# A change to a kernel

A Trainium2 kernel in raw Bass. Each change is traced through the code before it is run; then its result is given, and at the end why.

## The inputs

From the reference program:

~~~python
kernel_name = 'mk_conv_attn_hybrid_d4_conv_nchw256_r2_aa7cbd'
~~~

The reference program's inputs, by name, type and shape:

~~~text
x: float32 [4, 128, 32, 32]
L0_conv_gn_gamma: float32 [128]
L0_conv_gn_beta: float32 [128]
L0_conv_qkv_w: float32 [384, 128]
L0_conv_qkv_b: float32 [384]
L0_conv_proj_w: float32 [128, 128]
L0_conv_proj_b: float32 [128]
L1_conv_w_out: float32 [128, 128]
L1_conv_b_out: float32 [128]
L2_attn_w_qkv: float32 [128, 768]
L2_attn_w_out: float32 [256, 128]
L2_attn_b_out: float32 [128]
L2_ffn_Wr: float32 [128, 8]
L2_ffn_br: float32 [8]
L2_ffn_W1: float32 [8, 128, 128]
L2_ffn_b1: float32 [8, 128]
L2_ffn_g1: float32 [8, 128]
L2_ffn_be1: float32 [8, 128]
L2_ffn_m1: float32 [8, 128]
L2_ffn_v1: float32 [8, 128]
L2_ffn_W2: float32 [8, 128, 128]
L2_ffn_b2: float32 [8, 128]
L2_ffn_g2: float32 [8, 128]
L2_ffn_be2: float32 [8, 128]
L2_ffn_m2: float32 [8, 128]
L2_ffn_v2: float32 [8, 128]
L2_ffn_Wo: float32 [8, 128, 128]
L2_ffn_bo: float32 [8, 128]
L3_attn_g_in_w: float32 [384, 128]
L3_attn_g_in_b: float32 [384]
L3_attn_g_out_w: float32 [128, 128]
L3_attn_g_out_b: float32 [128]
L3_attn_t_in_w: float32 [384, 128]
L3_attn_t_in_b: float32 [384]
L3_attn_t_out_w: float32 [128, 128]
L3_attn_t_out_b: float32 [128]
L3_attn_fus_w1: float32 [256, 256]
L3_attn_fus_b1: float32 [256]
L3_attn_fus_w2: float32 [128, 256]
L3_attn_fus_b2: float32 [128]
L3_attn_ffn_w1: float32 [256, 128]
L3_attn_ffn_b1: float32 [256]
L3_attn_ffn_w2: float32 [128, 256]
L3_attn_ffn_b2: float32 [128]
L3_attn_gn_g: float32 [128]
L3_attn_gn_b: float32 [128]
L3_attn_fn_g: float32 [128]
L3_attn_fn_b: float32 [128]
L3_ffn_W_gat: float32 [128, 16]
L3_ffn_att_src: float32 [4, 4]
L3_ffn_att_dst: float32 [4, 4]
L3_ffn_b_gat: float32 [16]
L3_ffn_ln_gamma: float32 [16]
L3_ffn_ln_beta: float32 [16]
L3_ffn_W1: float32 [4, 128, 256]
L3_ffn_b1: float32 [4, 256]
L3_ffn_W2: float32 [4, 256, 128]
L3_ffn_b2: float32 [4, 128]
L3_ffn_edge_index: int32 [2, 524288]
~~~

## The kernel

This version passes the check below. Parts that the changes do not touch are left out, as marked.

~~~python
import itertools
from contextlib import ExitStack, contextmanager
import concourse.bass as bass
from concourse import mybir
F32 = mybir.dt.float32
BF16 = mybir.dt.bfloat16
I32 = mybir.dt.int32
ALU = mybir.AluOpType
ACT = mybir.ActivationFunctionType
AX = mybir.AxisListType
P = 128
B, IMG = 4, 32
N = IMG * IMG
# ... lines 14 to 16 left out
BANK = 512
NC2 = N // BANK
# ... lines 19 to 62 left out
        self.engine, self.sem, self.count = engine, sem, 0
# ... lines 64 to 74 left out
    def wait(self, engine, b, count=None):
# ... lines 76 to 106 left out
def product_pass(nc, ps, n, product, evacuate, by="ad"):
    ring = ps.shape[1]
    with stage(nc, "product_ready", "off_by_act", "off_by_dve") as (block, ready, by_act, by_dve):
# ... lines 110 to 128 left out
def turn_tiles(nc, ps, ident, pairs, combine=None):
# ... lines 130 to 133 left out
    def evacuate(on_act, i, bank):
# ... lines 135 to 138 left out
        if on_act:
            return nc.scalar.copy(out, in_)
# ... lines 141 to 143 left out
def make_constants(nc, k, link, first):
# ... lines 145 to 147 left out
    def same_group(t, size, value):
        link(nc.gpsimd.memset(t[:], value))
        n = P // size
        if t.shape[1] == n:
            low, high, view = [[-size, n]], [[size, n]], t[:]
        else:
            low, high = [[-size, n], [0, size]], [[size, n], [0, size]]
            view = t[:].rearrange("p (n s) -> p n s", s=size)
        select(view, 0, low, 0.0, ALU.is_ge)
        link(nc.gpsimd.affine_select(out=view, in_=view, compare_op=ALU.is_ge, fill=0.0,
                                     base=size - 1, pattern=high, channel_multiplier=-1))
# ... lines 159 to 168 left out
    for t, d, shifts in ((k.place16, 16, 13), (k.place32, 32, 5)):
        link(nc.gpsimd.memset(t[:], 0.0))
        H = P // d
        same_group(t[:, (shifts - 1) * H:shifts * H], d, 1.0)
# ... lines 173 to 192 left out
def begin(nc, k, w, parts, pad):
    with ExitStack() as c:
# ... lines 195 to 199 left out
        ps = c.enter_context(psum(nc, "ps_w", [P, 6, BANK], F32))
# ... lines 201 to 203 left out
        rows += [(C_MOE + E1 * i, w[f"L2_ffn_{n}"]) for i, n in enumerate("b1 g1 be1 m1 v1 b2 g2 be2 m2 v2".split())]
# ... lines 205 to 241 left out
        order = [0, None] + list(range(1, len(groups)))
        (block, cleared, image_in, pressing_in, rows_in, loaded, made, listed, turned, off, v_cleared, chained, scaled,
         *opening_signals) = c.enter_context(stage(
             nc, "cleared", "image_in", "pressing_in", "rows_in", "loaded", "made", "listed", "turned", "off", "v_cleared",
             "chained", "scaled", *Opening.SIGNALS))
# ... lines 247 to 272 left out
        def _(pe):
            def turn(i):
                j = order[i]
# ... lines 276 to 289 left out
            for i in range(2, len(order)):
                turn(i)
        def carry_turned(i):
            j = order[i]
# ... lines 294 to 327 left out
        def _(dve):
            link = linker(dve, chained)
# ... lines 330 to 340 left out
            for i in range(2, len(order)):
                carry_off(i)
            dve.wait_ge(off, len(order))
# ... lines 344 to 365 left out
def group_norm(nc, k, x, out, mean_matrix, gamma, beta):
    with ExitStack() as c:
        stats = c.enter_context(sbuf(nc, "gn_stats", [P, NC2, 6], F32))
        s = c.enter_context(sbuf(nc, "gn_s", [P, 8], F32))
        ps = c.enter_context(psum(nc, "gn_ps", [P, BANK], F32))
        block, chained, ready, averaged, rooted = c.enter_context(stage(nc, "chained", "moments", "averaged", "rooted"))
        @block.vector
        def _(dve):
            link = linker(dve, chained)
# ... lines 375 to 391 left out
            in_ = x.rearrange("p (h w) -> p h w", w=IMG) if len(out.shape) == 3 else x
# ... lines 393 to 401 left out
def layer_norm(nc, k, x, out, gamma=None, beta=None, ps=None, turned=None):
    with ExitStack() as c:
        stats = c.enter_context(sbuf(nc, "ln_stats", [P, NT, 6], F32))
        s = c.enter_context(sbuf(nc, "ln_s", [P, NT, 2], F32))
        block, chained, collected, ready, rooted, normed, half_ready, turned_ready, off = c.enter_context(stage(
            nc, "chained", "collected", "variance", "rooted", "normed", "half_ready", "turned_ready", "off"))
        HALF = NT // 2
        @block.vector
        def _(dve):
            link = linker(dve, chained)
# ... lines 412 to 421 left out
            if gamma is not None:
                for u in range(2):
                    dve.wait_ge(normed, HALF * (u + 1))
                    half = out[:, HALF * u:HALF * (u + 1)]
                    link(nc.vector.tensor_tensor(half, half, gamma.unsqueeze(1).broadcast_to([P, HALF, P]), ALU.mult))
                    nc.vector.tensor_tensor(half, half, beta.unsqueeze(1).broadcast_to([P, HALF, P]),
                                            ALU.add).then_inc(half_ready, 1)
            if turned is not None:
                dve.wait_ge(turned_ready, 2)
                nc.vector.tensor_copy(chunk(turned, 1), ps[:, 1]).then_inc(off, 1)
        @block.scalar
        def _(act):
            act.wait_ge(ready, NT)
            nc.scalar.activation(s[:, :, 1], s[:, :, 1], ACT.Sqrt, bias=k.eps[:, 0:1]).then_inc(rooted, 1)
            if turned is not None:
                act.wait_ge(turned_ready, 1)
                nc.scalar.copy(chunk(turned, 0), ps[:, 0]).then_inc(off, 1)
        if turned is not None:
            @block.tensor
            def _(pe):
                for u in range(2):
                    if gamma is not None:
                        pe.wait_ge(half_ready, u + 1)
                    for t in range(HALF):
                        if gamma is None:
                            pe.wait_ge(normed, HALF * u + t + 1)
                        last = nc.tensor.transpose(ps[:, u, t * P:(t + 1) * P], out[:, HALF * u + t, :], k.ident[:])
                    last.then_inc(turned_ready, 1)
# ... lines 450 to 455 left out
def start_stacks(queue, k, hd, j):
    queue.wait_ge(k.parted, 32)
    for slot, blocks in enumerate(STACKS[hd]):
        for r, part in enumerate(blocks[j]):
# ... lines 460 to 462 left out
            queue.dma_start(slots, source).then_inc(k.stacked[j], 16)
# ... lines 464 to 467 left out
def dense_attention(nc, k, hd, o_cm, bias, w_out, finish, beside=None):
# ... lines 469 to 485 left out
    def tiles(lo, hi):
        return [("s", h, t, n) for h, t in (divmod(r, NT) for r in range(lo, min(hi, heads * NT))) for n in range(NC2)]
# ... lines 488 to 495 left out
    order = {"s": {}, "r": {}}
    for i, item in enumerate(items):
        order[item[0]][i] = len(order[item[0]])
    RING = 3
    with ExitStack() as c:
# ... lines 501 to 510 left out
        (block, ring_ready, reduced, rows_off, chained, parts_ready, st_ready, probs_ready, mixed_ready,
         off_by_act, off_by_dve, moved_even, moved_odd, normed, biased, projected, finished, edges_loaded, edges_linked,
         edges_coded, edges_chained, edges_folded, edges_stored) = c.enter_context(stage(
             nc, "ring_ready", "reduced", "rows_off", "chained", "parts_ready", "st_ready", "probs_ready",
# ... lines 515 to 517 left out
        moved = (moved_even, moved_odd)
# ... lines 519 to 524 left out
        def _(pe):
            def bank_free(i):
                if i >= RING:
                    kind = items[i - RING][0]
                    pe.wait_ge(reduced if kind == "s" else rows_off, order[kind][i - RING] + 1)
# ... lines 530 to 599 left out
        def _(act):
            def rows(h):
                for i in rows_of[h]:
                    n = items[i][2]
                    act.wait_ge(ring_ready, i + 1)
                    nc.scalar.copy(k.stacks[STACK:STACK + 3, 0, per * h + per - 1, n * BANK:(n + 1) * BANK],
                                   ring[STACK:STACK + 3, i % RING, :]).then_inc(rows_off, 1)
            def carry_off(g):
                act.wait_ge(mixed_ready, (ends[g] + 1) // visit)
                if share > 1:
                    if g >= 2:
                        act.wait_ge(moved[g % 2], 16 * MOVES * (g // 2))
                    nc.scalar.copy(raw[:, g % 2], O[:]).then_inc(off_by_act, 1)
                else:
                    for n in range(NC2):
                        nc.scalar.copy(rows_of_group(o_cm, g, n),
# ... lines 616 to 633 left out
        def _(dve):
            link = linker(dve, chained)
# ... lines 636 to 673 left out
            else:
                for both in moved:
# ... lines 676 to 684 left out
        if beside is not None:
            @block.gpsimd
            def _(pool):
                beside.split(pool, edges_loaded, edges_linked, edges_coded)
# ... lines 689 to 692 left out
        if share > 1:
            @block.sync
            def _(sp):
                for g in range(groups):
                    sp.wait_ge(off_by_act, g + 1)
                    for n in range(NC2):
                        for j in range(share):
                            at, to = width * (NC2 * j + n), hd * (share * g + j)
                            for half, x in enumerate((o_cm, den)):
                                sp.dma_start(x[to:to + hd, n * BANK:(n + 1) * BANK],
                                             raw[at + half * hd:at + (half + 1) * hd, g % 2, :]).then_inc(moved[g % 2], 16)
# ... lines 704 to 706 left out
class Opening:
# ... lines 708 to 713 left out
        self.ps = c.enter_context(psum(nc, "op_ps", [P, 2, BANK], F32))
    def signals(self, moments, averaged, rooted, normed, ready, off, rounded, rest, split):
        self.moments, self.averaged, self.rooted, self.normed = moments, averaged, rooted, normed
        self.ready, self.off, self.rounded, self.rest, self.split = ready, off, rounded, rest, split
# ... lines 718 to 742 left out
        nc, k, bank = self.nc, self.k, self.ps[:, i % 2]
# ... lines 744 to 754 left out
        nc, k, bank = self.nc, self.k, self.ps[:, i % 2]
# ... lines 756 to 758 left out
            affine(nc, True, chunk(self.qk[:, i // 2], i % 2), bank, scale, bias).then_inc(self.off, 1)
        else:
            t = 4 * (i - 4)
            affine(nc, True, k.v_ext[:, t:t + 4, :, 0:32], bank.rearrange("p (t h d) -> p t h d", t=4, d=32)).then_inc(self.off, 1)
    def round(self, act, j, part):
        if part == 0:
            act.wait_ge(self.off, 2 * (j + 1))
        else:
            act.wait_ge(self.rest, j + 1)
        self.nc.scalar.copy(self.parts[:, j, part], self.qk[:, j]).then_inc(self.rounded, 1)
    def subtract(self, queue, engine):
        qk, parts = self.qk, self.parts
        for j in range(2):
            queue.wait_ge(self.rounded, j + 1)
            engine.tensor_tensor(qk[:, j], qk[:, j], parts[:, j, 0], ALU.subtract).then_inc(self.rest, 1)
        for j in range(2):
            queue.wait_ge(self.rounded, 2 + j + 1)
            engine.tensor_tensor(parts[:, j, 2], qk[:, j], parts[:, j, 1], ALU.subtract).then_inc(self.split, 1)
    def store(self, sp):
        for j in range(2):
# ... lines 779 to 784 stand in the diff
    first = K // 2 if mirrored else 0
    order = list(range(first, K)) + list(range(first - 1, -1, -1))
    n_a = K - first
    rows_a, rows_b = n_a * H, first * H
    groups = K // SPREAD
    GR = SPREAD * H
    HALF = NT // 2
    SLOTS_OF_PROD = 4 if mirrored else 2
    TILE = 32
    in_tile = TILE // H
    sequence = [j for i in range(min(in_tile, n_a)) for j in range(i, n_a, in_tile)]
    together = 2 if mirrored else 1
    with ExitStack() as c:
        parts = c.enter_context(sbuf(nc, "loc_parts", [P, NT, groups, 3 * GR], BF16))
        att_t = c.enter_context(sbuf(nc, "loc_att_t", [3 * GR, groups, N], BF16))
        with ExitStack() as c2:
            att = c2.enter_context(sbuf(nc, "loc_att", [P, NT, KH], F32))
            small = c2.enter_context(sbuf(nc, "loc_small", [P, 2, NT, H], F32))
            prod = c2.enter_context(sbuf(nc, "loc_prod", [P, SLOTS_OF_PROD, N], F32))
            in_rows = c2.enter_context(sbuf(nc, "loc_rows", [rows_a, N], F32))
            if mirrored:
                R = IMG + 4
                padded = c2.enter_context(sbuf(nc, "loc_padded", [rows_a, R, R], F32))
                moved = c2.enter_context(sbuf(nc, "loc_moved", [rows_b, IMG, R], F32))
                in_rows_b = c2.enter_context(sbuf(nc, "loc_rows_b", [rows_b, N], F32))
# ... lines 810 to 822 stand in the diff
                return ps[:, g - NT // 2].bitcast(BF16)
            def carry_att(engine, on_act, g):
                engine.wait_ge(att_turned, g + 1)
                in_, o_ = att_bank(g)[0:3 * GR, :], att_t[:, g]
                (nc.scalar.copy(o_, in_) if on_act else nc.vector.tensor_copy(o_, in_)).then_inc(att_off, 1)
            def half(x, u):
                return x[:, HALF * u:HALF * (u + 1)]
            def grouped(u):
                return half(att, u).rearrange("p t (g r) -> p (t g) r", r=GR)
            def part(i, u):
                return half(parts, u)[:, :, :, i * GR:(i + 1) * GR].rearrange("p t g r -> p (t g) r")
            @block.tensor
            def _(pe):
                place_at = (place.shape[1] // H // 2) * H
                for i0 in range(0, n_a, together):
                    pair = sequence[i0:i0 + together]
                    pe.wait_ge(product_ready, NC2 * (i0 + len(pair)))
                    for n in range(NC2):
                        for i, j in enumerate(pair, i0):
                            tile, row = divmod(j, in_tile)
                            tile_rows = min(TILE, rows_a - TILE * tile)
                            last = nc.tensor.matmul(
                                ps[TILE * tile:TILE * tile + tile_rows, n],
                                place[:, place_at - row * H:place_at - row * H + tile_rows],
                                prod[:, i % SLOTS_OF_PROD, n * BANK:(n + 1) * BANK], start=(row == 0),
                                stop=(j + 1 == n_a or row + 1 == in_tile), tile_position=(0, TILE * tile))
                    last.then_inc(scored, len(pair))
                pe.wait_ge(rows_ready, NC2)
                for t in range(NT):
                    last = nc.tensor.transpose(turned[:, t // 2, t % 2, 0:rows_a], in_rows[:, t * P:(t + 1) * P],
                                               k.ident[0:rows_a, 0:rows_a])
                    if not mirrored:
                        last.then_inc(turned_ready, 1)
                if opened is not None:
                    opened.average(pe)
                    for i in range(2):
                        opened.product(pe, i)
# ... lines 860 to 866 stand in the diff
                    for i in range(2, 6):
                        opened.product(pe, i)
                pe.wait_ge(split, 2)
                for g in range(groups):
                    for t in range(NT):
                        last = nc.tensor.transpose(att_bank(g)[0:3 * GR, t * P:(t + 1) * P], parts[:, t, g], k.ident_b[:])
                    last.then_inc(att_turned, 1)
            if mirrored:
                @block.gpsimd
                def _(pool):
                    nc.gpsimd.memset(padded[:], 0.0).then_inc(zeroed, 1)
                    if opened is not None:
# ... lines 879 to 893 stand in the diff
            def _(dve):
                for i, j in enumerate(sequence):
                    if i >= SLOTS_OF_PROD:
                        dve.wait_ge(scored, i - SLOTS_OF_PROD + 1)
                    for n in range(NC2):
                        a, b_ = q(n), shifted_k(order[j], n)
                        o_ = prod[:, i % SLOTS_OF_PROD, n * BANK:(n + 1) * BANK]
                        if len(a.shape) == 3:
                            o_ = o_.rearrange("p (h w) -> p h w", w=IMG)
                        nc.vector.tensor_tensor(o_, a, b_, ALU.mult).then_inc(product_ready, 1)
# ... lines 904 to 916 stand in the diff
                    return x.rearrange("p t (s h) -> p t h s", h=H)
                def over_shifts(x):
                    return x.unsqueeze(2).broadcast_to([P, HALF, K, H])
                for u in range(2):
                    dve.wait_ge(turned_ready, HALF * (u + 1))
                    scores = turned[:, u * NT // 4:(u + 1) * NT // 4].rearrange("p b j f -> p (b j) f")[:, :, 0:KH]
                    if mask is not None:
                        link(nc.vector.tensor_tensor(heads_last(half(att, u)), heads_last(scores), half(
                            mask, u).unsqueeze(3).broadcast_to([P, HALF, K, H]), ALU.add))
                        scores = half(att, u)
                    link(nc.vector.tensor_reduce(half(small[:, 0], u), shifts_last(scores), AX.X, ALU.max))
                    nc.vector.tensor_tensor(heads_last(half(att, u)), heads_last(scores), over_shifts(
                        half(small[:, 0], u)), ALU.subtract).then_inc(shifted, 1)
                for u in range(2):
                    dve.wait_ge(exped, u + 1)
                    total = half(small[:, 1], u)
                    link(nc.vector.tensor_reduce(total, shifts_last(half(att, u)), AX.X, ALU.add))
                    link(nc.vector.reciprocal(total, total))
                    nc.vector.tensor_tensor(heads_last(half(att, u)), heads_last(half(att, u)), over_shifts(total),
                                            ALU.mult).then_inc(weighed, 1)
                for u in range(2):
                    dve.wait_ge(rounded, u + 1)
                    nc.vector.tensor_tensor(grouped(u), grouped(u), part(0, u), ALU.subtract).then_inc(rest_ready, 1)
                for u in range(2):
                    dve.wait_ge(rounded, 2 + u + 1)
                    nc.vector.tensor_tensor(part(2, u), grouped(u), part(1, u), ALU.subtract).then_inc(split, 1)
                for g in range(1, groups, 2):
                    carry_att(dve, False, g)
# ... lines 945 to 968 stand in the diff
                    if opened is not None:
                        opened.carry_off(act, 2 + u)
                if opened is not None:
                    opened.round(act, 0, 0)
                for u in range(2):
                    act.wait_ge(weighed, u + 1)
                    nc.scalar.copy(part(0, u), grouped(u)).then_inc(rounded, 1)
                    if u == 0 and opened is not None:
                        opened.round(act, 1, 0)
                for u in range(2):
                    act.wait_ge(rest_ready, u + 1)
                    nc.scalar.copy(part(1, u), grouped(u)).then_inc(rounded, 1)
                if opened is not None:
                    opened.round(act, 0, 1)
                    for i in range(4, 6):
                        opened.carry_off(act, i)
                carry_att(act, True, 0)
                if opened is not None:
                    opened.round(act, 1, 1)
                for g in range(2, groups, 2):
                    carry_att(act, True, g)
        with ExitStack() as c2:
            wide = c2.enter_context(psum(nc, "loc_wide", [P, 4, BANK], F32))
            acc = c2.enter_context(psum(nc, "loc_acc", [P, NC2, BANK], F32))
            RING = 8 if mirrored else 4
            LAG = 3
            weighed = c2.enter_context(sbuf(nc, "loc_weighed", [P, RING, BANK], F32))
# ... lines 996 to 1002 left out
            def _(pe):
                for i in range(len(steps) + LAG):
                    if i < len(steps):
# ... lines 1006 to 1008 left out
                        g, column = divmod(j, SPREAD)
# ... lines 1010 to 1012 left out
                    if i - LAG in by_pe:
                        j, n = steps[i - LAG]
                        pe.wait_ge(weighed_ready, i - LAG + 1)
                        nc.tensor.matmul(acc[:, n], w_out, weighed[:, (i - LAG) % RING], start=(j == 0),
# ... lines 1017 to 1028 left out
            def _(pool):
                for count, i in enumerate(by_pool):
                    j, n = steps[i]
                    pool.wait_ge(weighed_ready, i + 1)
                    if count >= NC2:
                        pool.wait_ge(added, count - NC2 + 1)
                        nc.gpsimd.tensor_tensor(partial[:, n], partial[:, n], weighed[:, i % RING],
                                                ALU.add).then_inc(added, 1)
                    else:
                        nc.gpsimd.tensor_copy(partial[:, n], weighed[:, i % RING]).then_inc(added, 1)
            @block.vector
            def _(dve):
                for i, (j, n) in enumerate(steps):
# ... lines 1042 to 1047 left out
                    v = shifted_v(order[j], n)
                    a, o_ = wide[:, i % 4], weighed[:, i % RING]
                    if len(v.shape) == 3:
                        a, o_ = (y.rearrange("p (h w) -> p h w", w=IMG) for y in (a, o_))
                    nc.vector.tensor_tensor(o_, a, v, ALU.mult).then_inc(weighed_ready, 1)
# ... lines 1053 to 1055 left out
def chunk(a, n, size=BANK):
    return a[:, n * size:(n + 1) * size]
def turn_image(nc, k, ps, x, out, combine=None):
# ... lines 1059 to 1062 left out
def copy_blocks(nc, pairs):
    with stage(nc, "by_act", "by_dve") as (block, by_act, by_dve):
        @block.scalar
        def _(act):
            for out, in_ in pairs[1::2]:
                nc.scalar.copy(out, in_).then_inc(by_act, 1)
# ... lines 1069 to 1073 left out
def first_layers(nc, k, w):
    with ExitStack() as c:
        x = c.enter_context(sbuf(nc, "l0_x", [P, N], F32))
        parts = c.enter_context(sbuf(nc, "l0_parts", [P, 2, 3, N], BF16))
        pad = c.enter_context(sbuf(nc, "l1_pad", [P, IMG + 4, IMG + 4], F32))
# ... lines 1079 to 1095 left out
def local_attention_of_image(nc, k, b, x, pad, opening=None):
    with ExitStack() as c:
        def sb(name, shape):
            return c.enter_context(sbuf(nc, name, shape, F32))
        group_norm(nc, k, x[:], pad[:, 2:2 + IMG, 2:2 + IMG], k.mean4, None, None)
        rows = BANK // IMG
        def window(s, n):
            i, j = divmod(s, 5)
            return pad[:, n * rows + i:n * rows + i + rows, j:j + IMG]
# ... lines 1105 to 1107 left out
        local_attention(nc, k, 25, 8, lambda n: window(12, n), window, window, k.place16, k.spread16,
                        k.turned[:, 4, :], out, mirrored=True,
# ... lines 1110 to 1129 left out
def linear_attentions(nc, k):
    with ExitStack() as c:
# ... lines 1132 to 1134 left out
        names = ["turned_0", "turned_1", "turned_off_0", "turned_off_1", "kv_ready", "kv_off", "out_ready_0", "out_ready_1",
                 "out_off_0", "out_off_1", "moments_0", "moments_1", "rooted_0", "rooted_1", "scales_0", "scales_1",
                 "normed_0", "normed_1", "summed", "multiplied", "kv_rooted", "scaled", "dots_ready", "masked", "mo_ready",
                 "mo_off", "g_ready", "g_off", "biased", "bias_ready", "bias_off", "chained"]
        (block, turned_0, turned_1, turned_off_0, turned_off_1, kv_ready, kv_off, out_ready_0, out_ready_1, out_off_0,
         out_off_1, moments_0, moments_1, rooted_0, rooted_1, scales_0, scales_1, normed_0, normed_1, summed, multiplied,
         kv_rooted, scaled, dots_ready, masked, mo_ready, mo_off, g_ready, g_off, biased, bias_ready, bias_off,
         chained) = c.enter_context(stage(nc, *names))
# ... lines 1143 to 1209 left out
        def _(act):
            act.wait_ge(bias_ready, 1)
            nc.scalar.copy(f.bias[:], out_ps[:, 0, 0:P]).then_inc(bias_off, 1)
# ... lines 1213 to 1226 left out
            def program(b):
# ... lines 1228 to 1233 left out
                nc.scalar.copy(chunk(f.xc[:, b % 2], 0), bank).then_inc(turned[0].off, 1)
                for t in range(NT):
# ... lines 1236 to 1243 left out
                    nc.scalar.copy(kv[:, t], kv_ps[:, i % 2]).then_inc(kv_off, 1)
# ... lines 1245 to 1249 left out
                nc.scalar.copy(f.mo[:], dot_ps[:, 0, P:3 * P]).then_inc(mo_off.sem, 1)
# ... lines 1251 to 1254 left out
                nc.scalar.copy(f.g[:], dot_ps[:, 0, 3 * P:4 * P]).then_inc(g_off.sem, 1)
# ... lines 1256 to 1258 left out
                nc.scalar.copy(chunk(k.xn_cm[:, b], 0), bank).then_inc(turned[0].off, 1)
            f.start(program).finish()
        @block.vector
        def _(dve):
            chain = Chain(dve, chained)
# ... lines 1264 to 1331 left out
def mixture_weights(nc, k):
    with ExitStack() as c:
        feat = c.enter_context(sbuf(nc, "mw_feat", [P, N], F32))
        s = c.enter_context(sbuf(nc, "mw_s", [P, 2, NT], F32))
        ps = c.enter_context(psum(nc, "mw_ps", [P, 8, BANK], F32))
        with stage(nc, "chained") as (block, chained):
            @block.vector
            def _(dve):
                link = linker(dve, chained)
# ... lines 1341 to 1344 left out
        def product(i, bank):
            for t in range(NT):
                o_ = bank[:, t * E1:(t + 1) * E1]
                nc.tensor.matmul(o_, chunk(feat, t, P), k.wr[:], start=True, stop=False)
                last = nc.tensor.matmul(o_, k.ones_row[:], k.rows[0:1, 1, 0:E1], start=False, stop=True)
# ... lines 1350 to 1352 left out
        with stage(nc, "chained", "exped") as (block, chained, exped):
            @block.vector
            def _(dve):
                link = linker(dve, chained)
# ... lines 1357 to 1359 left out
                dve.wait_ge(exped, 1)
# ... lines 1361 to 1365 left out
            def _(act):
                act.wait_ge(chained, 2)
                nc.scalar.activation(k.mix[:], k.mix[:], ACT.Exp).then_inc(exped, 1)
        turn_tiles(nc, ps, k.ident, [([k.mix[:, t] for t in range(u, u + 4)],
                                      k.mix_t[:, u * P:(u + 4) * P].rearrange("p (k n) -> p k n", n=P)) for u in (0, 4)])
def batch_normed_mixtures(nc, k):
    with ExitStack() as c:
# ... lines 1373 to 1379 left out
        ps = c.enter_context(psum(nc, "bm_ps", [P, 8, BANK], F32))
        (block, hidden_ready, hidden_off, weighed, out_ready, added, mix_out, chained, *sems) = c.enter_context(
            stage(nc, "hidden_ready", "hidden_off", "weighed", "out_ready", "added", "mix_out", "chained",
# ... lines 1383 to 1390 left out
        def _(pe):
            def hidden(x, i):
                b, e = divmod(x, E1)
# ... lines 1394 to 1402 left out
            def out(x, u):
                b, e = divmod(x, E1)
# ... lines 1405 to 1411 left out
                pe.wait_ge(weighed, 2 * x + u + 1)
# ... lines 1413 to 1425 left out
        def _(act):
            for x in range(runs):
                e = x % E1
                for i in range(4):
                    j, n = divmod(i, 2)
# ... lines 1431 to 1445 left out
        def _(pool):
            for x in range(runs):
                b, e = divmod(x, E1)
                for u in range(2):
# ... lines 1450 to 1452 left out
                    nc.gpsimd.tensor_tensor(half(x, u), half(x, u), chunk(mix[:, e], u), ALU.mult).then_inc(weighed, 1)
        @block.vector
        def _(dve):
            link = linker(dve, chained)
# ... lines 1457 to 1464 left out
            for x in range(runs):
                b, e = divmod(x, E1)
# ... lines 1467 to 1475 left out
class Fourth:
# ... lines 1477 to 1480 left out
    RING, HALVES = 2, 3
# ... lines 1482 to 1489 left out
    WINDOW, LOCAL_HEADS = 5, 4
# ... lines 1491 to 1493 left out
    def __init__(self, nc, k, c):
# ... lines 1495 to 1519 left out
        self.rows, self.weighed = self.prod[0:self.ROWS, 0, :], self.prod[:].rearrange("p s (n q) -> p (s n) q", q=BANK)
# ... lines 1521 to 1523 left out
        self.both = sb("f_both", [P, 2, N])
# ... lines 1525 to 1542 left out
def fourth_layer_stream(nc, k, f, c):
    HD, HEADS, SHARE, GROUPS, IN_GROUP = f.HD, f.HEADS, f.SHARE, f.GROUPS, f.IN_GROUP
    STEPS, VISIT, PROBS, RING, HALVES, TURNS = f.STEPS, f.VISIT, f.PROBS, f.RING, f.HALVES, f.TURNS
# ... lines 1546 to 1550 left out
    def schedule(step, lo, hi):
        new = [("s", h, t, n) for h, t in (divmod(r, NT) for r in range(lo, min(hi, B * HEADS * NT)))
# ... lines 1553 to 1567 left out
    order, count = {}, {"s": 0, "r": 0}
    for i, item in enumerate(items):
        order[i] = count[item[0]]
# ... lines 1571 to 1583 left out
    moved, stacked = (moved_even, moved_odd), (stacked_0, stacked_1, stacked_2, stacked_3)
    def semaphore(name):
# ... lines 1586 to 1592 left out
    rounded, rest_ready, split, parted = (signal(n, 2) for n in ("rounded", "rest_ready", "split", "parted"))
    rounded.each, parted.each = 4, 32
# ... lines 1595 to 1597 left out
    weighed, added = signal("weighed", 10), signal("added", 8)
# ... lines 1599 to 1603 left out
    dve_pre, dve_local, dve_tail, pool_pre, pool_tail = (
        semaphore(n) for n in ("dve_pre", "dve_local", "dve_tail", "pool_pre", "pool_tail"))
    made, carried, shifted, cleared, laps_reduced, laps_counted = (semaphore(n) for n in (
        "made", "carried", "shifted", "cleared", "laps_reduced", "laps_counted"))
# ... lines 1608 to 1634 left out
    def _(pe):
# ... lines 1636 to 1659 left out
        def local(b):
# ... lines 1661 to 1692 left out
            for i in range(10):
                yield 41 + 2 * i
                n, j = divmod(i, 5)
# ... lines 1696 to 1783 left out
        def ring_free(i):
            if i >= RING:
                kind = items[i - RING][0]
                pe.wait_ge(reduced if kind == "s" else rows_off, order[i - RING] + 1)
# ... lines 1788 to 1807 left out
        def scores_transposed(s, n):
            h, m = steps[s]
            i = NC2 * s + n
            if i == 0:
                pe.wait_ge(made, 2)
                pe.wait_ge(shifted, 1)
# ... lines 1814 to 1836 left out
        before, beside = starts(pre, local, tail, first, tally)
# ... lines 1838 to 1861 left out
    def _(act):
# ... lines 1863 to 1870 left out
        def pre(b):
            xc = k.xn_cm[:, b]
            yield from normalise(f.xn[:, b % 3], k.t_tm[:, b], f.norm["pre"], pre_norm_ready, b, 1, 6, pre_normed)
            for u in range(2):
                yield 8 + 2 * u
                nc.scalar.copy(chunk(xc, u), x1.wait(act, pre_use(b, u))).then_inc(x1.off, 1)
            for i in range(4):
# ... lines 1878 to 1881 left out
                if i == 1:
# ... lines 1883 to 1886 left out
                    nc.scalar.copy(f.parts[:, 0], f.qk[:, 0]).then_inc(rounded.sem, 1)
            yield 19
            rest_ready.wait(act, b, 1)
            nc.scalar.copy(f.parts[:, 1], f.qk[:, 0]).then_inc(rounded.sem, 1)
# ... lines 1891 to 1899 left out
            nc.scalar.copy(f.parts[:, 0], f.qk[:, 1]).then_inc(rounded.sem, 1)
            yield 30
            rest_ready.wait(act, b, 2)
            nc.scalar.copy(f.parts[:, 1], f.qk[:, 1]).then_inc(rounded.sem, 1)
        def local(b):
            for i in range(6):
                yield 1 + 2 * i
                bank = x1.wait(act, local_use(b, i))
                j, n = divmod(i, 2)
# ... lines 1909 to 1917 left out
            for n in range(NC2):
                last = nc.scalar.copy(f.rows[:, n * BANK:(n + 1) * BANK], bank[32 * n:32 * n + f.ROWS, :])
# ... lines 1920 to 1925 left out
            nc.scalar.copy(f.att_parts[:, :, 0:f.ROWS], f.att[:]).then_inc(att_rounded.sem, 1)
            yield 34
            att_rest.wait(act, b)
            nc.scalar.copy(f.att_parts[:, :, f.ROWS:2 * f.ROWS], f.att[:]).then_inc(att_rounded.sem, 1)
            for u in range(2):
                yield 38 + 2 * u
                nc.scalar.copy(f.att_t[:, u * BANK:(u + 1) * BANK],
# ... lines 1933 to 1948 left out
        def tail(b):
            xc = k.xn_cm[:, b]
            for n in range(NC2):
                yield 25 + 2 * n
                if b == 0 and n == 0:
                    act.wait_ge(shifted, 1)
# ... lines 1955 to 1965 left out
            for u in range(2):
                yield 107 + 2 * u
                nc.scalar.copy(chunk(xc, u), x0.wait(act, tail_use(b, 16 + u))).then_inc(x0.off, 1)
# ... lines 1969 to 1981 left out
        def carry_off(group):
            act.wait_ge(mixed_ready, (last_step(group) + 1) // VISIT)
            if group >= 2:
                act.wait_ge(moved[group % 2], 16 * f.MOVES * (group // 2))
            nc.scalar.copy(f.raw[:, group % 2], O[:]).then_inc(o_off, 1)
        before, beside = starts(pre, local, tail)
# ... lines 1988 to 2009 left out
    def _(dve):
# ... lines 2011 to 2034 left out
        def local(b):
            K, H = f.WINDOW, f.LOCAL_HEADS
# ... lines 2037 to 2044 left out
            nc.vector.tensor_tensor(heads_last(f.att[:]), heads_last(scores), k.window_mask[:].unsqueeze(
                3).broadcast_to([P, NT, K, H]), ALU.add).then_inc(x1.off, 1)
# ... lines 2047 to 2120 left out
        def tally():
            yield tally_turn(0, 0)
            split.wait(dve, B - 1)
# ... lines 2124 to 2153 left out
        before, beside = starts(pre, local, tail, None, tally, (laps,))
        before.finish()
        dve.wait_ge(carried, 1)
        nc.vector.tensor_tensor(f.o_bias[:], ST[:, 0, 0:1], k.cols[:, C_G_OUT:C_G_OUT + 1], ALU.add).then_inc(shifted, 1)
# ... lines 2158 to 2167 left out
    def _(pool):
# ... lines 2169 to 2179 left out
        def pre(b):
# ... lines 2181 to 2183 left out
            for j in range(2):
                yield 16 if j == 0 else 27
                rounded.wait(pool, b, 2 * j + 1)
                nc.gpsimd.tensor_tensor(f.qk[:, j], f.qk[:, j], f.parts[:, 0], ALU.subtract).then_inc(rest_ready.sem, 1)
                yield 20 if j == 0 else 31
                rounded.wait(pool, b, 2 * j + 2)
                nc.gpsimd.tensor_tensor(f.parts[:, 2], f.qk[:, j], f.parts[:, 1], ALU.subtract).then_inc(split.sem, 1)
        def local(b):
# ... lines 2192 to 2198 left out
            for n in range(NC2):
                total = chunk(f.lq, n)
                for j in range(1, 5):
# ... lines 2202 to 2207 left out
                    nc.gpsimd.tensor_tensor(total, a, f.weighed[:, i % 4], ALU.add).then_inc(added.sem, 1)
# ... lines 2209 to 2237 left out
        before, beside = starts(pre, local, tail)
        nc.gpsimd.memset(f.v_ext[:], 1.0).then_inc(made, 1)
        before.finish()
        split.wait(pool, 0)
# ... lines 2242 to 2250 left out
    def _(sp):
        def pre(b):
            for j in range(2):
                yield 24 if j == 0 else 36
                split.wait(sp, b, j + 1)
# ... lines 2256 to 2290 left out
        def move(group):
            b, g = divmod(group, GROUPS)
            sp.wait_ge(o_off, group + 1)
            if g == 0 and b >= 1:
                x0.wait_off(sp, tail_use(b - 1, 1))
            for n in range(NC2):
                for j in range(SHARE):
                    at, h = 32 * (NC2 * j + n), SHARE * g + j
                    row = f.raw[at:at + 32, group % 2, :]
                    sp.dma_start(f.o_cm[HD * h:HD * (h + 1), n * BANK:(n + 1) * BANK],
                                 row[0:HD]).then_inc(moved[group % 2], 16)
                    sp.dma_start(f.den_dram[h:h + 1, n * BANK:(n + 1) * BANK],
                                 row[HD:HD + 1]).then_inc(moved[group % 2], 16)
# ... lines 2304 to 2307 left out
        before, beside = starts(pre, local, tail)
# ... lines 2309 to 2330 left out
        self.ps = c.enter_context(psum(nc, "gm_ps", [P, self.HIDDEN + self.OUT, BANK], F32))
# ... lines 2332 to 2444 left out
class EdgeSplit:
# ... lines 2446 to 2460 left out
    def split(self, pool, loaded, linked, coded):
# ... lines 2462 to 2679 left out
def take_largest(nc, link, candidates, out, rounds):
    for r in range(rounds):
        o_ = out[:, 8 * r:8 * r + 8]
        link(nc.vector.max(o_, candidates))
        link(nc.vector.match_replace(candidates, o_, candidates, 0.0))
class Taking:
# ... lines 2686 to 2707 left out
    def exponents(self, act, i, shifted, exped):
        _, lo, hi = PIECES[i]
        act.wait_ge(shifted, i + 1)
        self.nc.scalar.activation(self.n[:, 1], self.n[:, 1], ACT.Exp).then_inc(exped, 1)
        self.nc.scalar.activation(self.flat(self.p, hi - lo), self.flat(self.z, hi - lo), ACT.Exp).then_inc(exped, 1)
    @staticmethod
    def flat(x, slots):
        return x.rearrange("p h t j -> p (h t) j")[:, :, 0:slots]
    def band(self, dve, link, i, packed, shifted, exped, banded):
# ... lines 2717 to 2729 left out
        def flat(x):
# ... lines 2731 to 2745 left out
        nc.vector.tensor_tensor(z3, z3, over_slots(best), ALU.subtract).then_inc(shifted, 1)
        dve.wait_ge(exped, 2 * (i + 1))
# ... lines 2748 to 2882 left out
def choose_experts(nc, k, e, out):
    with ExitStack() as c:
# ... lines 2885 to 2887 left out
        st, both = sb("ch_st", [P, 6, MT]), sb("ch_both", [P, 3, GH, MT])
# ... lines 2889 to 2892 left out
        ps = c.enter_context(psum(nc, "ch_ps", [P, 2 * B, BANK], F32))
        (block, chained, rooted, exped, final, chosen, prepared, turned, carried, placed, gated, spread, mixed, added, tokens_turned, summed_by_dve, summed_by_act) = c.enter_context(stage(
             nc, "chained", "rooted", "exped", "final", "chosen", "prepared", "turned", "carried", "placed", "gated",
             "spread", "mixed", "added", "tokens_turned", "summed_by_dve", "summed_by_act"))
# ... lines 2897 to 2906 left out
        def _(dve):
# ... lines 2908 to 2912 left out
            dve.wait_ge(exped, 1)
# ... lines 2914 to 2949 left out
            dve.wait_ge(exped, 2)
# ... lines 2951 to 3014 left out
        def _(act):
            act.wait_ge(final, 1)
            nc.scalar.activation(both[:, 0:2], both[:, 0:2], ACT.Exp).then_inc(exped, 1)
            for i in range(0, GROUPS, 2):
                act.wait_ge(turned, i // 2 + 1)
                nc.scalar.copy(tokens(i).rearrange("p t n -> p (t n)"), ps[:, i]).then_inc(carried, 1)
# ... lines 3021 to 3023 left out
            nc.scalar.activation(s[:], s[:], ACT.Exp).then_inc(exped, 1)
            act.wait_ge(gated, 1)
            def carry_off(i):
                act.wait_ge(tokens_turned, i // 2 + 1)
                nc.scalar.copy(result(i), ps[:, i]).then_inc(summed_by_act, 1)
# ... lines 3029 to 3064 left out
def build(nc, w, out):
    with ExitStack() as c:
# ... lines 3067 to 3089 left out
        k.parted = c.enter_context(nc.semaphore("parted"))
        k.stacked = [c.enter_context(nc.semaphore(f"stacked_{g}")) for g in range(2)]
# ... lines 3092 to 3139 left out
~~~

## The check

Each version is built for the chip and then run in the instruction-level simulator with its race detector on. The run must end, and the outputs must be finite and agree with the reference within bounds. A version can fail by a data race, a semaphore race, a deadlock, NaN or inf, wrong values, a read of memory that it has not written, or a refusal by the build. The simulator fills memory that was never written with NaN and refuses most reads of bytes that still belong to an earlier tile. The race detector takes semaphore waits and drains, with what follows from them, as order. Queue order serves between TensorE's matmuls and transposes, except in the row-tile case below; on another engine it does not order a compute instruction's write after an earlier compute instruction's read, whatever the distance. It also counts as data races, when nothing orders them, two engines on one PSUM bank and 32-partition quadrant, reads included; two matmuls from different row tiles of one tiling mode into one bank and quadrant; and two Pool instructions in which different Q7 cores both read or both write the same 16 partitions, the cores being counted from each operand's start partition. A wait on an engine's compute instruction covers its earlier compute instructions. Most reads of SBUF or PSUM bytes last written under another tensor's name are refused, padding included.

## Change 1, to the kernel above

~~~diff
--- before.py
+++ after.py
@@ -779,6 +779,7 @@
             sp.wait_ge(self.split, j + 1)
             sp.dma_start(self.k.parts_dram[j].rearrange("s p n -> p s n"), self.parts[:, j]).then_inc(self.k.parted, 16)
 SPREAD = 5
+MOVED_BY_ACT = 5
 def local_attention(nc, k, K, H, q, shifted_k, shifted_v, place, spread, w_out, out, mask=None, mirrored=False,
                     next_stacks=None, opening=None):
     KH = K * H
@@ -810,13 +811,31 @@
             ps = c2.enter_context(psum(nc, "loc_ps", [P, NC2, BANK], F32))
             turned = c2.enter_context(psum(nc, "loc_turned", [P, NT // 2, 2, BANK // 2], F32))
             opened = None if opening is None else opening(c2, prod[:, 0], prod[:, 1:3])
-            (block, product_ready, scored, rows_ready, zeroed, pad_ready, moved_ready, rows_b_ready, turned_ready,
+            (block, product_ready, scored, rows_ready, zeroed, pad_ready, moved_ready, upper_ready, lower_ready, turned_ready,
              chained, shifted, exped, weighed, rest_ready, rounded, split, att_turned, att_off, *opening_signals) = c2.enter_context(stage(
-                nc, "product_ready", "scored", "rows_ready", "zeroed", "pad_ready", "moved_ready", "rows_b_ready",
-                "turned_ready", "chained", "shifted", "exped", "weighed", "rest_ready", "rounded", "split",
+                nc, "product_ready", "scored", "rows_ready", "zeroed", "pad_ready", "moved_ready", "upper_ready",
+                "lower_ready", "turned_ready", "chained", "shifted", "exped", "weighed", "rest_ready", "rounded", "split",
                 "att_turned", "att_off", *(() if opened is None else Opening.SIGNALS)))
             if opened is not None:
                 opened.signals(*opening_signals)
+            rows_b_ready = (upper_ready, lower_ready)
+            lines = IMG // NC2
+            def pad_of(n):
+                return padded[:, 2 + n * lines:2 + (n + 1) * lines, 2:2 + IMG]
+            def by_lines(x):
+                return x.rearrange("p (a b) -> p a b", b=IMG)
+            def move(queue, shifts):
+                flat = padded[:].rearrange("p a b -> p (a b)")
+                flat_moved = moved[:].rearrange("p a b -> p (a b)")
+                size = IMG * R - 4
+                queue.wait_ge(pad_ready, NC2)
+                for j in shifts:
+                    dy, dx = divmod(order[j], 5)
+                    start = (4 - dy) * R + 4 - dx
+                    queue.dma_start(flat_moved[(j - 1) * H:j * H, 0:size],
+                                    flat[j * H:(j + 1) * H, start:start + size]).then_inc(moved_ready, 16)
+            def carry_b(copy, n):
+                return copy(by_lines(in_rows_b[:, n * BANK:(n + 1) * BANK]), moved[:, n * lines:(n + 1) * lines, 0:IMG])
             def att_bank(g):
                 if g < NT // 2:
                     return turned[:, g].rearrange("p j f -> p (j f)").bitcast(BF16)
@@ -860,7 +879,7 @@
                 if mirrored:
                     for t in range(NT):
                         if t % HALF == 0:
-                            pe.wait_ge(rows_b_ready, t // HALF + 1)
+                            pe.wait_ge(rows_b_ready[t // HALF], 1)
                         nc.tensor.transpose(turned[:, t // 2, t % 2, rows_a:KH], in_rows_b[:, t * P:(t + 1) * P],
                                             k.ident[0:rows_b, 0:rows_b]).then_inc(turned_ready, 1)
                 if opened is not None:
@@ -879,15 +898,7 @@
                         opened.subtract(pool, nc.gpsimd)
                 @block.sync
                 def _(sp):
-                    flat = padded[:].rearrange("p a b -> p (a b)")
-                    flat_moved = moved[:].rearrange("p a b -> p (a b)")
-                    size = IMG * R - 4
-                    sp.wait_ge(pad_ready, NC2)
-                    for j in range(1, n_a):
-                        dy, dx = divmod(order[j], 5)
-                        start = (4 - dy) * R + 4 - dx
-                        sp.dma_start(flat_moved[(j - 1) * H:j * H, 0:size],
-                                     flat[j * H:(j + 1) * H, start:start + size]).then_inc(moved_ready, 16)
+                    move(sp, range(1, n_a - MOVED_BY_ACT))
                     if opened is not None:
                         opened.store(sp)
             @block.vector
@@ -904,13 +915,13 @@
                 if mirrored:
                     dve.wait_ge(zeroed, 1)
                     dve.wait_ge(scored, n_a)
-                    lines = IMG // NC2
-                    for n in range(NC2):
-                        nc.vector.tensor_copy(padded[:, 2 + n * lines:2 + (n + 1) * lines, 2:2 + IMG],
-                                              ps[0:rows_a, n].rearrange("p (a b) -> p a b", b=IMG)).then_inc(pad_ready, 1)
+                    nc.vector.tensor_copy(pad_of(0), by_lines(ps[0:rows_a, 0])).then_inc(pad_ready, 1)
                 link = linker(dve, chained)
                 if opened is not None:
                     opened.normalise(dve, link)
+                if mirrored:
+                    dve.wait_ge(moved_ready, 16 * (n_a - 1))
+                    carry_b(nc.vector.tensor_copy, 1).then_inc(lower_ready, 1)
                 def heads_last(x):
                     return x.rearrange("p t (s h) -> p t s h", h=H)
                 def shifts_last(x):
@@ -945,24 +956,20 @@
             @block.scalar
             def _(act):
                 act.wait_ge(scored, n_a)
-                lines = IMG // NC2
+                if mirrored:
+                    act.wait_ge(zeroed, 1)
+                    nc.scalar.copy(pad_of(1), by_lines(ps[0:rows_a, 1])).then_inc(pad_ready, 1)
                 for n in range(NC2):
-                    o_ = in_rows[:, n * BANK:(n + 1) * BANK]
-                    if mirrored:
-                        act.wait_ge(pad_ready, n + 1)
-                        nc.scalar.copy(o_.rearrange("p (a b) -> p a b", b=IMG),
-                                       padded[:, 2 + n * lines:2 + (n + 1) * lines, 2:2 + IMG]).then_inc(rows_ready, 1)
-                    else:
-                        nc.scalar.copy(o_, ps[0:rows_a, n]).then_inc(rows_ready, 1)
+                    nc.scalar.copy(in_rows[:, n * BANK:(n + 1) * BANK], ps[0:rows_a, n]).then_inc(rows_ready, 1)
+                if mirrored:
+                    move(act, range(n_a - MOVED_BY_ACT, n_a))
                 if opened is not None:
                     opened.root(act)
                     for i in range(2):
                         opened.carry_off(act, i)
                 if mirrored:
                     act.wait_ge(moved_ready, 16 * (n_a - 1))
-                    for n in range(NC2):
-                        nc.scalar.copy(in_rows_b[:, n * BANK:(n + 1) * BANK].rearrange("p (a b) -> p a b", b=IMG),
-                                       moved[:, n * lines:(n + 1) * lines, 0:IMG]).then_inc(rows_b_ready, 1)
+                    carry_b(nc.scalar.copy, 0).then_inc(upper_ready, 1)
                 for u in range(2):
                     act.wait_ge(shifted, u + 1)
                     nc.scalar.activation(half(att, u), half(att, u), ACT.Exp).then_inc(exped, 1)
~~~

### Trace

1. The diff, hunk by hunk.
   - `MOVED_BY_ACT = 5` is added.
   - `rows_b_ready` becomes the tuple `(upper_ready, lower_ready)`, and the helpers `pad_of`, `by_lines`, `move` and `carry_b` are added. They touch `padded`, `moved`, `in_rows_b`, `pad_ready` and `moved_ready`.
   - PE waits for `rows_b_ready[t // HALF]` to reach 1.
   - SP issues only `range(1, n_a - MOVED_BY_ACT)` of the moves.
   - DVE copies only PSUM bank 0 into `padded`, and later copies half 1 of `in_rows_b`.
   - ACT copies bank 1 into `padded`, fills `in_rows` from `ps` instead of `padded`, issues five moves, and copies half 0 of `in_rows_b`.

2. Sizes. The mirrored call passes K = 25 and H = 8. So `first` = 12, `n_a` = 13, `rows_a` = 104, `rows_b` = 96. With NC2 = 2 and IMG = 32, `lines` = 16 and R = 36. `pad_of(0)` is lines 2..17 and `pad_of(1)` is lines 18..33, both in columns 2..33. `by_lines` gives [104, 16, 32], which matches. The two writers of `padded` touch disjoint bytes.

3. Does each writer of `padded` come after the Pool memset? DVE has `dve.wait_ge(zeroed, 1)` and ACT now has `act.wait_ge(zeroed, 1)`. Both precede their copies. Both engines also wait for `scored` to reach 13, and the last PE matmuls for both banks precede that increment. Closed by these two waits.

4. Can `pad_ready` be met by the wrong increments? It receives one increment from DVE and one from ACT, total 2. `move` waits for `NC2` = 2, which is the full total, so both halves are in place. ACT's wait comes after its own copy on its queue, and DVE's copy comes before `opened.normalise`, so neither side blocks the other.

5. Moves. SP runs j = 1..7 (7 DMAs) and ACT runs j = 8..12 (5 DMAs), 12 in all and 192 increments. Both readers wait for 16 * 12 = 192.
   - The Trainium skill's page on DMA says that a shared count with several DMAs in flight misleads at intermediate values. Here only the full total is waited for.
   - j = 1 writes partitions 0..7 of `moved` from 8..15 of `padded`; j = 7 writes 48..55; j = 12 writes 88..95 from 96..103. These are disjoint.
   - Size is 32 * 36 - 4 = 1148. The largest start is 4 * 36 + 4 = 148, and 148 + 1148 = 1296 = 36 * 36, which is in bounds.
   - `carry_b` reads at most index 31 * 36 + 31 = 1147, which is written.
   - A DMA started from ACT is a legal hardware-generated one.

6. `in_rows_b`. ACT writes columns 0..511 and increments `upper_ready`; DVE writes 512..1023 and increments `lower_ready`. PE at t = 0 waits for the first and at t = 4 for the second. Transposes t = 0..3 read columns 0..511 and t = 4..7 read 512..1023. Each semaphore has one producer and one increment. Had one shared semaphore been used, the first wait could be met by either engine; the tuple closes that.

7. Deadlock? ACT runs its copies, `move(act, ...)`, `opened.root`, two carries, then the wait for 192. DVE runs its copy, `opened.normalise`, then the wait for 192. The ACT DMAs are issued before `root`, so DVE's wait needs nothing that follows it. PE needs `rows_ready` = 2 before `opened.average`, and ACT gives both before `root`. The bodies of `normalise` and `root` are left out, but their order relative to each other is kept. No cycle appears in the printed lines.

8. `in_rows`. The removed ACT code read `padded` after `act.wait_ge(pad_ready, n + 1)`. The new loop reads `ps[0:rows_a, n]` for n = 0 and n = 1. Who else reads those banks? DVE runs `nc.vector.tensor_copy(pad_of(0), by_lines(ps[0:rows_a, 0]))`. Is that ordered with ACT's n = 0 copy?
   - ACT's order: wait `scored` 13, wait `zeroed` 1, copy bank 1 to `pad_of(1)`, copy bank 0 to `in_rows`, copy bank 1 to `in_rows`, then `move` with its wait for `pad_ready`.
   - DVE's order: wait `zeroed` 1, wait `scored` 13, copy bank 0, increment `pad_ready`.
   - ACT's first wait on anything DVE signals after its bank-0 read is the one inside `move`, after both `in_rows` copies. In the other direction, DVE waits for nothing from ACT before its bank-0 copy.
   - Both accesses cover partitions 0..103 of bank 0, that is all four quadrants. They are reads by two different engines of one bank and quadrant, with no semaphore between them.

9. Is the overlap also real in time? Both engines are released by the same last `scored` increment. By the skill's cycle table for VectorE and ScalarE, DVE's PSUM copy takes about (120 + 512) / 0.96 = 658 ns, and ACT's copy of bank 1 about (172 + 512) / 1.2 = 570 ns. ACT then begins bank 0 while DVE may still be reading it. The skill's PSUM page says a ScalarE read against a VectorE read on one bank and quadrant raises the collision error, and that colliding readers mostly get wrong data. Doing bank 1 first on ACT staggers the engines but orders nothing.

10. Bank 1 is read only by ACT, twice, so it has no partner on DVE. On the path that is not mirrored DVE does not read `ps`, and ACT's loop is as before. The pair in bank 0 exists only when `mirrored=True`, which the call in `local_attention_of_image` sets.

11. Weighing. The moves, the split of `in_rows_b`, the counts and the bounds hold. The fault met first is the unordered DVE and ACT reads of `ps` bank 0, partitions 0..103. It does not depend on the schedule, since no semaphore connects them, and it stands in the first mirrored local attention. The forecast is a data race in the form of a PSUM bank conflict.

Verdict before the run: it fails with a data race (chance of passing: 4 in 100).

### Result

The version failed with a data race.

~~~text
PsumBankConflict: PSUM bank conflict (core 0): Activation READ(loc_ps_136) and the earlier DVE READ(loc_ps_136) both use PSUM bank 0, partitions 0-31, and nothing orders them: the earlier instruction is DVE instruction #270 and engine Activation is only synchronized with DVE instructions through #269.
Prior Instruction I-1732 : DVE TensorCopy wait:S[scored_142]>=13 out=[dt.float32@loc_padded_133_set+74:[[1296, 104], [36, 16], [1, 32]]] in=[dt.float32@loc_ps_136_set:[[1024, 104], [1, 512]]]  update:S[pad_ready_145]++1
Current Instruction I-1809 : ACT TensorCopy out=[dt.float32@loc_rows_132_set:[[1024, 104], [1, 512]]] in=[dt.float32@loc_ps_136_set:[[1024, 104], [1, 512]]]  update:S[rows_ready_143]++1
~~~

## Trying a fix

Step 8 found this: I-1732 is DVE's `pad_of(0)` copy, #270, and I-1809 is ACT's n = 0 copy into `in_rows`; both read `loc_ps_136` bank 0. ACT needs DVE's `pad_ready` increment before that loop; waiting there for `NC2` supplies it.

~~~diff
--- before.py
+++ after.py
@@ -960,4 +960,5 @@
                     act.wait_ge(zeroed, 1)
                     nc.scalar.copy(pad_of(1), by_lines(ps[0:rows_a, 1])).then_inc(pad_ready, 1)
+                    act.wait_ge(pad_ready, NC2)
                 for n in range(NC2):
                     nc.scalar.copy(in_rows[:, n * BANK:(n + 1) * BANK], ps[0:rows_a, n]).then_inc(rows_ready, 1)
~~~

`pad_ready` gets exactly two increments, one from each engine, so a count of 2 covers DVE's read of bank 0 before ACT's. DVE's copy waits only for `zeroed` and `scored`, neither of which needs ACT's new wait, so no cycle arises. No semaphore or space is added. The remaining risk is a second fault hidden in `opened.normalise`, likely unaffected, or in the moved `in_rows_b` copies; the printed counts support both. Chance of passing: 90 in 100.

The patched version passed the check.

The run confirms that ordering the two bank 0 reads removes the fault; the patched version was not run on a chip. The patch cures it: the wait stands directly before ACT's n = 0 copy, which needs it, and the n = 1 copy already followed that copy on ACT's queue. "the printed counts support both" goes too far: the body of `opened.normalise` is left out.

## Why change 1 failed

Two engines on one PSUM bank and quadrant need an order, reads included; the check states this rule. Before the change, ACT waited for `pad_ready` and filled `in_rows` from `padded`, so of the two engines DVE alone read the scores in `ps` in the mirrored pass. Where the reads overlap, a chip would meet the collision that step 9 describes. This kernel was not run on a chip.

The trace in hindsight. The forecast was right, and step 8 decided it: it named the pair and found no wait between the two reads.

Step 5 is false where it says "The largest start is 4 * 36 + 4 = 148". For j = 1..12, `order[j]` is 13..24. The largest start is at shift 13, with dy = 2 and dx = 3: 2 * 36 + 1 = 73. The access then ends at 73 + 1148 = 1221, inside 1296, so the bounds still close.

Step 7 leaned in part on the left-out bodies of `normalise` and `root`, and said so. The patched version keeps the split moves and the two `rows_b_ready` semaphores, so its pass agrees in the simulator with the conclusions of steps 4 to 7. The trace named no second fault, and the run showed none.

To carry over. When a copy on one engine is changed to read PSUM directly instead of an SBUF copy made by another engine, check that semaphore waits or drains, or what follows from them, order the two engines' reads of that bank and quadrant. The old wait on the copy may have been the only order, and reading another bank first does not replace it.
